# Ring-slot accounting between TensorE and ScalarE, with the first row block taken out of the steady-state loops of the four compute engines

A Trainium2 kernel in raw Bass, reviewed for correctness before it was run.

## The reference

~~~python
import numpy as np
import jax
import jax.numpy as jnp
def _softmax(x, axis=-1):
    return jax.nn.softmax(x, axis=axis)
def _gelu(x):
    return jax.nn.gelu(x, approximate=True)
def _silu(x):
    return jax.nn.silu(x)
def _sigmoid(x):
    return jax.nn.sigmoid(x)
def _layernorm(x, axis=-1, eps=1e-05):
    m = jnp.mean(x, axis=axis, keepdims=True)
    v = jnp.var(x, axis=axis, keepdims=True)
    return (x - m) / jnp.sqrt(v + eps)
def _scatter_add(tgt, idx, src, axis=0):
    return tgt.at[idx].add(src)
def _segment_sum(src, seg, n):
    return jax.ops.segment_sum(src, seg, n)
kernel_name = 'mk_adj_preln_d1_adj_r2_b22382'
def setup_inputs(seed: int=0):
    np.random.seed(seed)
    _w = jnp.asarray
    def _rec_inputs():
        import jax
        import jax.numpy as jnp
        _gk = jax.random.key(seed)
        x = -0.0005963 + 1.001 * jax.random.normal(jax.random.fold_in(_gk, 1), (2048, 256), jnp.float32)
        _a = jax.random.bernoulli(jax.random.fold_in(_gk, 2), 0.0078125, (2048, 2048))
        _a = jnp.logical_or(_a, jnp.swapaxes(_a, -1, -2))
        _a = jnp.logical_or(_a, jnp.eye(2048, dtype=bool))
        _af = _a.astype(jnp.float32)
        adj = _af
        return (x, adj)
    x, adj = _rec_inputs()
    def _L0_gnn_setup():
        import jax, jax.numpy as jnp
        import numpy as np
        N = 3072
        D_IN = 256
        D_OUT = 256
        DENSITY = 0.005
        key = jax.random.key(seed)
        ks = jax.random.split(key, 12)
        x = jax.random.normal(ks[0], (N, D_IN), dtype=jnp.float32)
        adj_a = (jax.random.uniform(ks[1], (N, N)) < DENSITY).astype(jnp.float32)
        adj_b = (jax.random.uniform(ks[2], (N, N)) < DENSITY).astype(jnp.float32)
        W_sa = jax.random.normal(ks[3], (D_IN, D_OUT), dtype=jnp.float32) * (1.414 / np.sqrt(D_IN + D_OUT))
        a_sa = jax.random.normal(ks[4], (1, 2 * D_OUT), dtype=jnp.float32) * (1.414 / np.sqrt(1 + 2 * D_OUT))
        stdv = 1.0 / np.sqrt(D_OUT)
        W_gcnb = jax.random.uniform(ks[5], (D_IN, D_OUT), minval=-stdv, maxval=stdv, dtype=jnp.float32)
        b_gcnb = jax.random.uniform(ks[6], (D_OUT,), minval=-stdv, maxval=stdv, dtype=jnp.float32)
        s = 1.0 / np.sqrt(2 * D_IN)
        Wa = jax.random.uniform(ks[7], (1, 2 * D_IN), minval=-s, maxval=s, dtype=jnp.float32)
        ba = jax.random.uniform(ks[8], (1,), minval=-s, maxval=s, dtype=jnp.float32)
        Wb = jax.random.uniform(ks[9], (1, 2 * D_IN), minval=-s, maxval=s, dtype=jnp.float32)
        bb = jax.random.uniform(ks[10], (1,), minval=-s, maxval=s, dtype=jnp.float32)
        return {'x': x, 'adj_a': adj_a, 'adj_b': adj_b, 'W_sa': W_sa, 'a_sa': a_sa, 'W_gcnb': W_gcnb, 'b_gcnb': b_gcnb, 'Wa': Wa, 'ba': ba, 'Wb': Wb, 'bb': bb}
    _L0_gnn_all = _L0_gnn_setup()
    _L0_gnn_in = {k: v for k, v in _L0_gnn_all.items() if k in ('W_sa', 'a_sa', 'W_gcnb', 'b_gcnb', 'Wa', 'ba', 'Wb', 'bb')}
    del _L0_gnn_all
    return {'x': x, 'adj': adj, 'L0_gnn_W_sa': _L0_gnn_in['W_sa'], 'L0_gnn_a_sa': _L0_gnn_in['a_sa'], 'L0_gnn_W_gcnb': _L0_gnn_in['W_gcnb'], 'L0_gnn_b_gcnb': _L0_gnn_in['b_gcnb'], 'L0_gnn_Wa': _L0_gnn_in['Wa'], 'L0_gnn_ba': _L0_gnn_in['ba'], 'L0_gnn_Wb': _L0_gnn_in['Wb'], 'L0_gnn_bb': _L0_gnn_in['bb']}
def reference(x, adj, L0_gnn_W_sa, L0_gnn_a_sa, L0_gnn_W_gcnb, L0_gnn_b_gcnb, L0_gnn_Wa, L0_gnn_ba, L0_gnn_Wb, L0_gnn_bb):
    import jax
    import jax.numpy as jnp
    def _L0_gnn_ref(x, adj_a, adj_b, W_sa, a_sa, W_gcnb, b_gcnb, Wa, ba, Wb, bb):
        import jax, jax.numpy as jnp
        import numpy as np
        N = 3072
        D_IN = 256
        D_OUT = 256
        DENSITY = 0.005
        type_sum_a = adj_a @ x
        type_sum_b = adj_b @ x
        attn_a = jax.nn.sigmoid(jnp.concatenate([type_sum_a, x], axis=1) @ Wa.T + ba)
        attn_b = jax.nn.sigmoid(jnp.concatenate([type_sum_b, x], axis=1) @ Wb.T + bb)
        h = x @ W_sa
        Hd = h.shape[1]
        s_left = h @ a_sa[0, :Hd]
        s_right = h @ a_sa[0, Hd:]
        scores = s_left[:, None] + s_right[None, :]
        e = jnp.where(adj_a != 0, jnp.exp(-jax.nn.leaky_relu(scores, 0.01)), 0.0)
        attn = e / (jnp.sum(e, axis=1, keepdims=True) + 1e-05)
        x_a = attn @ h
        x_b = adj_b @ (x @ W_gcnb) + b_gcnb
        return jax.nn.sigmoid(attn_a * x_a + attn_b * x_b)
    h = jnp.maximum(_layernorm(x, axis=-1), 0.0)
    x = x + _L0_gnn_ref(h, adj, adj, L0_gnn_W_sa, L0_gnn_a_sa, L0_gnn_W_gcnb, L0_gnn_b_gcnb, L0_gnn_Wa, L0_gnn_ba, L0_gnn_Wb, L0_gnn_bb)
    return x
_drawn_inputs = setup_inputs
def setup_inputs(seed=0):
    import zlib
    import numpy as np
    out = dict(_drawn_inputs(seed))
    spreads = {}
    factors = {'L0_gnn_W_sa': 22.263, 'L0_gnn_a_sa': 40.735, 'L0_gnn_b_gcnb': 46.802, 'L0_gnn_Wa': 4.748}
    for name, (base, spread) in spreads.items():
        noise = np.random.default_rng([zlib.crc32(name.encode()), seed]).standard_normal(out[name].shape)
        drawn = base * np.exp(spread * noise) if base else spread * noise
        out[name] = jnp.asarray(drawn.astype(out[name].dtype))
    for name, factor in factors.items():
        out[name] = (out[name] * factor).astype(out[name].dtype)
    return out
~~~

## The kernel before

This version passed the check below.

~~~python
import concourse.bass as bass
from concourse import mybir
from contextlib import ExitStack
P = 128
def graph_layer(nc, x, adj, w_sa, a_sa, w_gcnb, b_gcnb, wa, ba, wb, bb, out):
    f32, f32r, i32 = mybir.dt.float32, mybir.dt.float32r, mybir.dt.int32
    ALU, ACT = mybir.AluOpType, mybir.ActivationFunctionType
    N, D = x.shape
    LN_EPS, DEN_EPS, SLOPE = 1e-5, 1e-5, 0.01
    DC = D // P
    JB = N // P
    GROUP = 4
    GROUPS = JB // GROUP
    GW = GROUP * P
    RB = 2
    ROWS = RB * P
    BLOCKS = N // ROWS
    TB = 2
    TW = TB * P
    TILES = N // TW
    LOAD = 2
    LOADS = TILES // LOAD
    SUM = D + 2
    GATE = D
    SELF = D + 2
    CAT = D + 6
    RING = 4
    ERING = 2
    STAGE_AHEAD = 4
    AHEAD = 2
    UNITS = 1 + 2 * GROUP
    FIRST = AHEAD + 1
    assert TILES % RING == 0 and AHEAD < RING and N == BLOCKS * ROWS
    with ExitStack() as ctx:
        def sb(name, shape, dt=f32):
            return ctx.enter_context(nc.sbuf_tensor(name, [P] + shape, dt))
        def sem(name):
            return ctx.enter_context(nc.semaphore(name))
        ident = sb("ident", [P])
        x_sb = sb("x_sb", [JB, D])
        stats = sb("stats", [JB, 6])
        mean_var = sb("mean_var", [JB, 2])
        std = sb("std", [JB])
        rstd = sb("rstd", [JB])
        xn = sb("xn", [2, GROUP, D])
        hnT_hi = sb("hnT_hi", [2, DC, GW], f32r)
        hnT_lo = sb("hnT_lo", [2, DC, GW], f32r)
        w_sa_sb = sb("w_sa_sb", [DC, D])
        w_sa_hi = sb("w_sa_hi", [DC, D], f32r)
        w_sa_lo = sb("w_sa_lo", [DC, D], f32r)
        w_cat = sb("w_cat", [DC, CAT])
        w_cat_hi = sb("w_cat_hi", [DC, CAT], f32r)
        w_cat_lo = sb("w_cat_lo", [DC, CAT], f32r)
        gate_rows = sb("gate_rows", [D])
        a_all = sb("a_all", [2 * D])
        b_all = sb("b_all", [D])
        bias4 = sb("bias4", [4])
        dot_junk = sb("dot_junk", [D])
        neg_v = sb("neg_v", [DC, 2])
        neg_vl_hi = sb("neg_vl_hi", [DC, P], f32r)
        neg_vl_lo = sb("neg_vl_lo", [DC, P], f32r)
        neg_sl = sb("neg_sl", [N])
        own = sb("own", [JB, 4])
        g_hi = sb("g_hi", [JB, SUM], f32r)
        g_lo = sb("g_lo", [JB, SUM], f32r)
        h_hi = sb("h_hi", [JB, SUM], f32r)
        h_lo = sb("h_lo", [JB, SUM], f32r)
        adj_sb = sb("adj_sb", [LOADS, RB, LOAD * TW])
        score = sb("score", [RING, TB, ROWS])
        e = sb("e", [ERING, TB, ROWS])
        adjT = sb("adjT", [RING, TB, ROWS], f32r)
        e_hi = sb("e_hi", [RING, TB, ROWS], f32r)
        e_lo = sb("e_lo", [RING, TB, ROWS], f32r)
        adj_sum = sb("adj_sum", [RB, SUM])
        att_sum = sb("att_sum", [RB, SUM])
        logit = sb("logit", [RB, 2])
        exp_neg = sb("exp_neg", [RB, 2])
        one_plus = sb("one_plus", [RB, 2])
        gate = sb("gate", [RB, 2])
        den = sb("den", [RB])
        inv_den = sb("inv_den", [RB])
        att_scale = sb("att_scale", [RB])
        conv = sb("conv", [RB, D])
        att = sb("att", [RB, D])
        mixed = sb("mixed", [RB, D])
        sig = sb("sig", [RB, D])
        y = sb("y", [RB, D])
        bank = [ctx.enter_context(nc.psum_tensor(f"bank{i}", [P, 512], f32)) for i in range(8)]
        adj_acc, att_acc = bank[0:RB], bank[RB:2 * RB]
        staged = [bank[4 + i][:, :].rearrange("p (b r) -> p b r", b=TB) for i in range(RING)]
        x_loaded = [sem(f"x_loaded{g}") for g in range(GROUPS)]
        weights_loaded = sem("weights_loaded")
        rows_loaded = sem("rows_loaded")
        adj_loaded = [sem(f"adj_loaded{q}") for q in range(LOADS)]
        ident_cleared = sem("ident_cleared")
        ident_ready = sem("ident_ready")
        consts_ready = sem("consts_ready")
        dve_steps = sem("dve_steps")
        var_ready = sem("var_ready")
        std_ready = sem("std_ready")
        xn_ready = sem("xn_ready")
        gate_cols_ready = sem("gate_cols_ready")
        w_cat_ready = sem("w_cat_ready")
        w_hi_ready = sem("w_hi_ready")
        w_lo_ready = sem("w_lo_ready")
        v_ready = sem("v_ready")
        xn_transposed = sem("xn_transposed")
        hnT_hi_ready = sem("hnT_hi_ready")
        hnT_lo_ready = sem("hnT_lo_ready")
        unit_done = sem("unit_done")
        unit_hi_taken = sem("unit_hi_taken")
        unit_lo_taken = sem("unit_lo_taken")
        negsum_ready = sem("negsum_ready")
        arg_ready = sem("arg_ready")
        exp_ready = sem("exp_ready")
        e_zeroed = sem("e_zeroed")
        tile_transposed = sem("tile_transposed")
        adjT_ready = sem("adjT_ready")
        e_ready = sem("e_ready")
        e_hi_ready = sem("e_hi_ready")
        e_lo_ready = sem("e_lo_ready")
        slots_free = sem("slots_free")
        adj_sum_taken = [sem(f"adj_sum_taken{r}") for r in range(RB)]
        att_sum_taken = [sem(f"att_sum_taken{r}") for r in range(RB)]
        logit_ready = sem("logit_ready")
        exp_neg_ready = sem("exp_neg_ready")
        den_ready = sem("den_ready")
        inv_den_ready = sem("inv_den_ready")
        one_plus_ready = sem("one_plus_ready")
        gate_ready = sem("gate_ready")
        att_scale_ready = sem("att_scale_ready")
        conv_ready = sem("conv_ready")
        att_ready = sem("att_ready")
        mixed_ready = sem("mixed_ready")
        tanh_ready = sem("tanh_ready")
        sig_ready = sem("sig_ready")
        y_ready = sem("y_ready")
        stored = sem("stored")
        def lo_units(n):
            return n - (n + UNITS - 1) // UNITS
        ALL_UNITS = GROUPS * UNITS
        def apart(engine, value):
            value = value if isinstance(value, int) else engine.to_reg(value)
            engine.wait_ge(ident_ready, 1)
            return value
        def steps_of_body(s, ahead):
            return [(s, t) for t in range(ahead, TILES)] + [(s + 1, t) for t in range(ahead)]
        def after(s, t):
            return (s, t + 1) if t + 1 < TILES else (s + 1, 0)
        x_rows = x.rearrange("(g b p) d -> g p b d", p=P, b=GROUP)
        adj_rows = adj.rearrange("(s r p) j -> s p r j", p=P, r=RB)
        out_rows = out.rearrange("(s r p) d -> s p r d", p=P, r=RB)
        block = ctx.enter_context(nc.Block())
        @block.sync
        def _(sp):
            for g in range(GROUPS):
                sp.dma_start(x_sb[:, g * GROUP:(g + 1) * GROUP, :], x_rows[g]).then_inc(x_loaded[g], 16)
            def load(s, q):
                cols = slice(q * LOAD * TW, (q + 1) * LOAD * TW)
                sp.dma_start(adj_sb[:, q, :, :], adj_rows[s, :, :, cols]).then_inc(adj_loaded[q], 16)
            def store(s):
                sp.wait_ge(y_ready, s + 1)
                sp.dma_start(out_rows[s], y[:, :, :]).then_inc(stored, 16)
            def load_block(s):
                for q in range(LOADS):
                    sp.wait_ge(tile_transposed, TILES * (s - 1) + LOAD * (q + 1))
                    load(s, q)
            for q in range(LOADS):
                load(0, q)
            load_block(1)
            with sp.Fori(2, BLOCKS) as s:
                load_block(s)
                store(s - 2)
            store(BLOCKS - 2)
            store(BLOCKS - 1)
            sp.wait_ge(stored, 16 * BLOCKS)
        @block.gpsimd
        def _(pool):
            nc.gpsimd.memset(ident[:, :], 0.0).then_inc(ident_cleared, 1)
            pool.wait_ge(ident_cleared, 1)
            nc.gpsimd.affine_select(out=ident[:, :], in_=ident[:, :], compare_op=ALU.not_equal, fill=1.0,
                                    base=0, pattern=[[-1, P]], channel_multiplier=1).then_inc(ident_ready, 1)
            nc.gpsimd.memset(h_hi[:, :, D:D + 1].bitcast(f32), 1.0)
            nc.gpsimd.memset(h_hi[:, :, D + 1:SUM].bitcast(f32), 0.0)
            nc.gpsimd.memset(h_lo[:, :, D:SUM].bitcast(f32), 0.0)
            nc.gpsimd.memset(bias4[:, 2:4], 0.0)
            nc.gpsimd.memset(w_cat[:, :, CAT - 1:CAT], 0.0).then_inc(consts_ready, 1)
            def step(s, t):
                n = s * TILES + t
                used = apart(pool, n - RING + 1)
                if not isinstance(n, int) or n >= RING:
                    pool.wait_ge(e_ready, used)
                left = neg_sl[:, bass.ds(s * ROWS, ROWS)].unsqueeze(1).broadcast_to([P, TB, ROWS])
                right = own[:, t * TB:(t + 1) * TB, 2:3].broadcast_to([P, TB, ROWS])
                nc.gpsimd.tensor_tensor(score[:, t % RING], left, right, ALU.add).then_inc(negsum_ready, 1)
                used = apart(pool, n - ERING + 1)
                if not isinstance(n, int) or n >= ERING:
                    pool.wait_ge(e_lo_ready, used)
                nc.gpsimd.memset(e[:, t % ERING], 0.0).then_inc(e_zeroed, 1)
            def finish(s):
                pool.wait_ge(adj_sum_taken[RB - 1], s + 1)
                pool.wait_ge(mixed_ready, s)
                nc.gpsimd.tensor_tensor(conv[:, :, :], adj_sum[:, :, 0:D],
                                        b_all[:, :].unsqueeze(1).broadcast_to([P, RB, D]),
                                        ALU.add).then_inc(conv_ready, 1)
                count = apart(pool, s + 1)
                pool.wait_ge(tanh_ready, count)
                nc.gpsimd.tensor_scalar(sig[:, :, :], sig[:, :, :], 0.5, 0.5, ALU.mult,
                                        ALU.add).then_inc(sig_ready, 1)
                pool.wait_ge(sig_ready, s + 1)
                pool.wait_ge(stored, 16 * s)
                nc.gpsimd.tensor_tensor(y[:, :, :], sig[:, :, :], x_sb[:, bass.ds(s * RB, RB), :],
                                        ALU.add).then_inc(y_ready, 1)
            pool.wait_ge(unit_hi_taken, ALL_UNITS)
            pool.wait_ge(unit_lo_taken, lo_units(ALL_UNITS))
            pool.wait_ge(weights_loaded, 16 * WEIGHT_LOADS)
            for t in range(FIRST):
                step(0, t)
            with pool.Fori(0, BLOCKS - 1) as s:
                for at, t in steps_of_body(s, FIRST):
                    step(at, t)
                finish(s)
            for t in range(FIRST, TILES):
                step(BLOCKS - 1, t)
            finish(BLOCKS - 1)
        @block.scalar
        def _(act):
            act.dma_start(gate_rows[0:2, :], wa.rearrange("o (h d) -> (o h) d", h=2)).then_inc(rows_loaded, 16)
            act.dma_start(gate_rows[2:4, :], wb.rearrange("o (h d) -> (o h) d", h=2)).then_inc(rows_loaded, 16)
            act.dma_start(w_sa_sb[:, :, :], w_sa.rearrange("(c p) n -> p c n", p=P)).then_inc(weights_loaded, 16)
            act.dma_start(a_all[:, :], a_sa.broadcast_to([P, 2 * D])).then_inc(weights_loaded, 16)
            act.dma_start(w_cat[:, :, 0:D], w_gcnb.rearrange("(c p) n -> p c n", p=P)).then_inc(weights_loaded, 16)
            act.dma_start(bias4[:, 0:1], ba.unsqueeze(0).broadcast_to([P, 1])).then_inc(weights_loaded, 16)
            act.dma_start(bias4[:, 1:2], bb.unsqueeze(0).broadcast_to([P, 1])).then_inc(weights_loaded, 16)
            act.dma_start(b_all[:, :], b_gcnb.unsqueeze(0).broadcast_to([P, D])).then_inc(weights_loaded, 16)
            def standard_deviation(g):
                act.wait_ge(var_ready, g + 1)
                tokens = slice(g * GROUP, (g + 1) * GROUP)
                nc.scalar.activation(std[:, tokens], mean_var[:, tokens, 1], ACT.Sqrt,
                                     bias=LN_EPS).then_inc(std_ready, 1)
            def hidden_hi(g):
                act.wait_ge(xn_transposed, g + 1)
                if g >= 2:
                    act.wait_ge(unit_done, (g - 1) * UNITS)
                for c in range(DC):
                    nc.scalar.activation(hnT_hi[:, g % 2, c, :], bank[4 + DC * (g % 2) + c][:, :],
                                         ACT.Relu).then_inc(hnT_hi_ready, 1)
            def products_hi(g):
                u = g * UNITS
                act.wait_ge(unit_done, u + 1)
                nc.scalar.activation(neg_sl[:, g * GW:(g + 1) * GW], bank[u % 4][:, :],
                                     ACT.Copy).then_inc(unit_hi_taken, 1)
                for j in range(g * GROUP, (g + 1) * GROUP):
                    u += 1
                    act.wait_ge(unit_done, u + 1)
                    nc.scalar.activation(g_hi[:, j, :], bank[u % 4][:, 0:SUM], ACT.Copy).then_inc(unit_hi_taken, 1)
                    u += 1
                    act.wait_ge(unit_done, u + 1)
                    nc.scalar.activation(h_hi[:, j, 0:D], bank[u % 4][:, 0:D], ACT.Copy).then_inc(unit_hi_taken, 1)
            standard_deviation(0)
            act.wait_ge(weights_loaded, 16 * WEIGHT_LOADS)
            nc.scalar.activation(w_sa_hi[:, :, :], w_sa_sb[:, :, :], ACT.Copy).then_inc(w_hi_ready, 1)
            act.wait_ge(w_cat_ready, 1)
            nc.scalar.activation(w_cat_hi[:, :, :], w_cat[:, :, :], ACT.Copy).then_inc(w_hi_ready, 1)
            standard_deviation(1)
            hidden_hi(0)
            standard_deviation(2)
            hidden_hi(1)
            products_hi(0)
            standard_deviation(3)
            hidden_hi(2)
            products_hi(1)
            hidden_hi(3)
            products_hi(2)
            products_hi(3)
            def exponential(s, t):
                act.wait_ge(arg_ready, s * TILES + t + 1)
                nc.scalar.activation(score[:, t % RING], score[:, t % RING], ACT.Exp).then_inc(exp_ready, 1)
            def step(s, t, last=False):
                n = s * TILES + t
                act.wait_ge(tile_transposed, n + 1)
                act.wait_ge(slots_free, n + 1)
                nc.scalar.activation(adjT[:, t % RING], staged[t % RING], ACT.Copy).then_inc(adjT_ready, 1)
                act.wait_ge(e_ready, n + 1)
                nc.scalar.activation(e_hi[:, t % RING], e[:, t % ERING], ACT.Copy).then_inc(e_hi_ready, 1)
                if not last:
                    exponential(*after(s, t))
            def finish(s):
                act.wait_ge(slots_free, RING + TILES * (s + 1))
                act.wait_ge(att_ready, s)
                for r in range(RB):
                    nc.scalar.activation(att_sum[:, r, :], att_acc[r][:, 0:SUM],
                                         ACT.Copy).then_inc(att_sum_taken[r], 1)
                act.wait_ge(logit_ready, s + 1)
                nc.scalar.activation(exp_neg[:, :, :], logit[:, :, :], ACT.Exp, scale=-1.0).then_inc(exp_neg_ready, 1)
                act.wait_ge(mixed_ready, s + 1)
                act.wait_ge(y_ready, s)
                nc.scalar.activation(sig[:, :, :], mixed[:, :, :], ACT.Tanh, scale=0.5).then_inc(tanh_ready, 1)
            exponential(0, 0)
            for t in range(AHEAD):
                step(0, t)
            with act.Fori(0, BLOCKS - 1) as s:
                for at, t in steps_of_body(s, AHEAD):
                    step(at, t)
                finish(s)
            for t in range(AHEAD, TILES):
                step(BLOCKS - 1, t, last=t == TILES - 1)
            finish(BLOCKS - 1)
        @block.vector
        def _(dve):
            links = [0]
            def link(ins):
                links[0] += 1
                ins.then_inc(dve_steps, 1)
                dve.wait_ge(dve_steps, links[0])
            def normalise(g):
                blocks = range(g * GROUP, (g + 1) * GROUP)
                dve.wait_ge(x_loaded[g], 16)
                for b in blocks:
                    last = nc.vector.bn_stats(stats[:, b, :], x_sb[:, b, :])
                link(last)
                for b in blocks:
                    last = nc.vector.bn_aggr(mean_var[:, b, :], stats[:, b, :])
                last.then_inc(var_ready, 1)
                dve.wait_ge(std_ready, g + 1)
                link(nc.vector.reciprocal(rstd[:, g * GROUP:(g + 1) * GROUP], std[:, g * GROUP:(g + 1) * GROUP]))
                if g >= 2:
                    dve.wait_ge(xn_transposed, g - 1)
                for b in blocks:
                    last = nc.vector.tensor_scalar(xn[:, g % 2, b % GROUP, :], x_sb[:, b, :], mean_var[:, b, 0:1],
                                                   rstd[:, b:b + 1], ALU.subtract, ALU.mult)
                last.then_inc(xn_ready, 1)
            def hidden_lo(g):
                for c in range(DC):
                    dve.wait_ge(hnT_hi_ready, g * DC + c + 1)
                    nc.vector.scalar_tensor_tensor(hnT_lo[:, g % 2, c, :], bank[4 + DC * (g % 2) + c][:, :], 0.0,
                                                   hnT_hi[:, g % 2, c, :].bitcast(f32), ALU.max,
                                                   ALU.subtract).then_inc(hnT_lo_ready, 1)
            def products_lo(g):
                u = g * UNITS
                for j in range(g * GROUP, (g + 1) * GROUP):
                    u += 1
                    dve.wait_ge(unit_hi_taken, u + 1)
                    nc.vector.tensor_tensor(g_lo[:, j, :], bank[u % 4][:, 0:SUM], g_hi[:, j, :].bitcast(f32),
                                            ALU.subtract)
                    nc.vector.tensor_tensor(own[:, j, :], bank[u % 4][:, SELF:CAT], bias4[:, :],
                                            ALU.add).then_inc(unit_lo_taken, 1)
                    u += 1
                    dve.wait_ge(unit_hi_taken, u + 1)
                    nc.vector.tensor_tensor(h_lo[:, j, 0:D], bank[u % 4][:, 0:D], h_hi[:, j, 0:D].bitcast(f32),
                                            ALU.subtract).then_inc(unit_lo_taken, 1)
            normalise(0)
            dve.wait_ge(weights_loaded, 16 * WEIGHT_LOADS)
            for c in range(DC):
                for k in range(2):
                    link(nc.vector.tensor_tensor_reduce(out=dot_junk[:, :], in0=w_sa_sb[:, c, :],
                                                        in1=a_all[:, k * D:(k + 1) * D], scale=-1.0, scalar=0.0,
                                                        op0=ALU.mult, op1=ALU.add,
                                                        accum_out=neg_v[:, c, k:k + 1]))
            neg_vl = neg_v[:, :, 0:1].broadcast_to([P, DC, P])
            link(nc.vector.tensor_copy(neg_vl_hi[:, :, :], neg_vl))
            nc.vector.tensor_tensor(neg_vl_lo[:, :, :], neg_vl, neg_vl_hi[:, :, :].bitcast(f32),
                                    ALU.subtract).then_inc(v_ready, 1)
            dve.wait_ge(consts_ready, 1)
            nc.vector.tensor_copy(w_cat[:, :, SELF + 2:SELF + 3], neg_v[:, :, 1:2])
            dve.wait_ge(gate_cols_ready, 1)
            nc.vector.tensor_copy(w_cat[:, :, GATE:GATE + 4].rearrange("p c (h w) -> p c h w", h=2),
                                  bank[3][:, 0:4 * DC].rearrange("p (c w h) -> p c h w", c=DC, w=2)
                                  ).then_inc(w_cat_ready, 1)
            normalise(1)
            dve.wait_ge(w_hi_ready, 2)
            nc.vector.tensor_tensor(w_sa_lo[:, :, :], w_sa_sb[:, :, :], w_sa_hi[:, :, :].bitcast(f32), ALU.subtract)
            nc.vector.tensor_tensor(w_cat_lo[:, :, :], w_cat[:, :, :], w_cat_hi[:, :, :].bitcast(f32),
                                    ALU.subtract).then_inc(w_lo_ready, 1)
            hidden_lo(0)
            normalise(2)
            hidden_lo(1)
            products_lo(0)
            normalise(3)
            hidden_lo(2)
            products_lo(1)
            hidden_lo(3)
            products_lo(2)
            products_lo(3)
            def argument(s, t):
                dve.wait_ge(negsum_ready, s * TILES + t + 1)
                nc.vector.scalar_tensor_tensor(score[:, t % RING], score[:, t % RING], SLOPE, score[:, t % RING],
                                               ALU.mult, ALU.min).then_inc(arg_ready, 1)
            def step(s, t, last=False):
                n = s * TILES + t
                count = apart(dve, n + 1)
                dve.wait_ge(exp_ready, count)
                dve.wait_ge(e_zeroed, count)
                dve.wait_ge(adjT_ready, count)
                nc.vector.copy_predicated(e[:, t % ERING], staged[t % RING].bitcast(i32),
                                          score[:, t % RING]).then_inc(e_ready, 1)
                if not last:
                    argument(*after(s, t))
                dve.wait_ge(e_hi_ready, n + 1)
                nc.vector.tensor_tensor(e_lo[:, t % RING], e[:, t % ERING], e_hi[:, t % RING].bitcast(f32),
                                        ALU.subtract).then_inc(e_lo_ready, 1)
            def finish(s):
                dve.wait_ge(slots_free, RING + TILES * (s + 1))
                dve.wait_ge(conv_ready, s)
                for r in range(RB):
                    nc.vector.tensor_copy(adj_sum[:, r, :], adj_acc[r][:, 0:SUM]).then_inc(adj_sum_taken[r], 1)
                for r in range(RB):
                    dve.wait_ge(adj_sum_taken[r], s + 1)
                nc.vector.tensor_tensor(logit[:, :, :], adj_sum[:, :, GATE:GATE + 2],
                                        own[:, bass.ds(s * RB, RB), 0:2], ALU.add).then_inc(logit_ready, 1)
                for r in range(RB):
                    dve.wait_ge(att_sum_taken[r], s + 1)
                nc.vector.tensor_scalar(den[:, :], att_sum[:, :, D], DEN_EPS, None, ALU.add).then_inc(den_ready, 1)
                dve.wait_ge(den_ready, s + 1)
                nc.vector.reciprocal(inv_den[:, :], den[:, :]).then_inc(inv_den_ready, 1)
                dve.wait_ge(exp_neg_ready, s + 1)
                nc.vector.tensor_scalar(one_plus[:, :, :], exp_neg[:, :, :], 1.0, None,
                                        ALU.add).then_inc(one_plus_ready, 1)
                dve.wait_ge(one_plus_ready, s + 1)
                nc.vector.reciprocal(gate[:, :, :], one_plus[:, :, :]).then_inc(gate_ready, 1)
                dve.wait_ge(gate_ready, s + 1)
                dve.wait_ge(inv_den_ready, s + 1)
                nc.vector.tensor_tensor(att_scale[:, :], gate[:, :, 0], inv_den[:, :],
                                        ALU.mult).then_inc(att_scale_ready, 1)
                dve.wait_ge(att_scale_ready, s + 1)
                for r in range(RB):
                    last = nc.vector.tensor_scalar(att[:, r, :], att_sum[:, r, 0:D], att_scale[:, r:r + 1], None,
                                                   ALU.mult)
                last.then_inc(att_ready, 1)
                dve.wait_ge(att_ready, s + 1)
                dve.wait_ge(conv_ready, s + 1)
                dve.wait_ge(tanh_ready, s)
                for r in range(RB):
                    last = nc.vector.scalar_tensor_tensor(mixed[:, r, :], conv[:, r, :], gate[:, r, 1:2], att[:, r, :],
                                                          ALU.mult, ALU.add)
                last.then_inc(mixed_ready, 1)
            argument(0, 0)
            for t in range(AHEAD):
                step(0, t)
            with dve.Fori(0, BLOCKS - 1) as s:
                for at, t in steps_of_body(s, AHEAD):
                    step(at, t)
                finish(s)
            for t in range(AHEAD, TILES):
                step(BLOCKS - 1, t, last=t == TILES - 1)
            finish(BLOCKS - 1)
        @block.tensor
        def _(pe):
            pe.sem_inc(slots_free, RING)
            pe.wait_ge(ident_ready, 1)
            pe.wait_ge(rows_loaded, 32)
            for c in range(DC):
                last = nc.tensor.transpose(bank[3][:, 4 * c:4 * c + 4], gate_rows[0:4, c * P:(c + 1) * P],
                                           ident[0:4, 0:4])
            last.then_inc(gate_cols_ready, 1)
            def transpose_tokens(g):
                pe.wait_ge(xn_ready, g + 1)
                if g >= 2:
                    pe.wait_ge(hnT_hi_ready, DC * (g - 1))
                    pe.wait_ge(hnT_lo_ready, DC * (g - 1))
                for c in range(DC):
                    for b in range(GROUP):
                        last = nc.tensor.transpose(bank[4 + DC * (g % 2) + c][:, b * P:(b + 1) * P],
                                                   xn[:, g % 2, b, c * P:(c + 1) * P], ident[:, :])
                last.then_inc(xn_transposed, 1)
            def free_bank(u):
                if u >= 4:
                    pe.wait_ge(unit_hi_taken, u - 3)
                    pe.wait_ge(unit_lo_taken, lo_units(u - 3))
            def split_product(dst, stationary, moving):
                (s_hi, s_lo), (m_hi, m_lo) = stationary, moving
                for c in range(DC):
                    for i, (lhs, rhs) in enumerate(((s_hi, m_hi), (s_hi, m_lo), (s_lo, m_hi))):
                        last = nc.tensor.matmul(dst, lhs[:, c, :], rhs[:, c, :], start=c == 0 and i == 0,
                                                stop=c == DC - 1 and i == 2)
                return last
            def products(g):
                pe.wait_ge(hnT_hi_ready, DC * (g + 1))
                pe.wait_ge(hnT_lo_ready, DC * (g + 1))
                u = g * UNITS
                free_bank(u)
                split_product(bank[u % 4][:, :], (neg_vl_hi, neg_vl_lo),
                              (hnT_hi[:, g % 2], hnT_lo[:, g % 2])).then_inc(unit_done, 1)
                for b in range(GROUP):
                    cols = slice(b * P, (b + 1) * P)
                    tokens = (hnT_hi[:, g % 2, :, cols], hnT_lo[:, g % 2, :, cols])
                    u += 1
                    free_bank(u)
                    split_product(bank[u % 4][:, 0:CAT], tokens, (w_cat_hi, w_cat_lo)).then_inc(unit_done, 1)
                    u += 1
                    free_bank(u)
                    split_product(bank[u % 4][:, 0:D], tokens, (w_sa_hi, w_sa_lo)).then_inc(unit_done, 1)
            transpose_tokens(0)
            transpose_tokens(1)
            pe.wait_ge(v_ready, 1)
            pe.wait_ge(w_hi_ready, 2)
            pe.wait_ge(w_lo_ready, 1)
            products(0)
            transpose_tokens(2)
            products(1)
            transpose_tokens(3)
            products(2)
            products(3)
            def transpose_tile(s, t):
                n = s * TILES + t
                pe.wait_ge(adj_loaded[t // LOAD], 16 * (s + 1))
                if not isinstance(n, int) or n >= RING:
                    pe.wait_ge(e_ready, n - RING + 1)
                for b in range(TB):
                    for r in range(RB):
                        c0 = (t % LOAD) * TW + b * P
                        last = nc.tensor.transpose(staged[t % RING][:, b, r * P:(r + 1) * P],
                                                   adj_sb[:, t // LOAD, r, c0:c0 + P], ident[:, :])
                last.then_inc(tile_transposed, 1)
            def sum_tile(s, t):
                n = s * TILES + t
                pe.wait_ge(adjT_ready, n + 1)
                pe.wait_ge(e_hi_ready, n + 1)
                pe.wait_ge(e_lo_ready, n + 1)
                for r in range(RB):
                    if t == 0:
                        pe.wait_ge(adj_sum_taken[r], s)
                        pe.wait_ge(att_sum_taken[r], s)
                    rows = slice(r * P, (r + 1) * P)
                    for b in range(TB):
                        j = t * TB + b
                        first, final = t == 0 and b == 0, t == TILES - 1 and b == TB - 1
                        a = adjT[:, t % RING, b, rows]
                        nc.tensor.matmul(adj_acc[r][:, 0:SUM], a, g_hi[:, j, :], start=first, stop=False)
                        nc.tensor.matmul(adj_acc[r][:, 0:SUM], a, g_lo[:, j, :], start=False, stop=final)
                        hi, lo = e_hi[:, t % RING, b, rows], e_lo[:, t % RING, b, rows]
                        nc.tensor.matmul(att_acc[r][:, 0:SUM], hi, h_hi[:, j, :], start=first, stop=False)
                        nc.tensor.matmul(att_acc[r][:, 0:SUM], hi, h_lo[:, j, :], start=False, stop=False)
                        last = nc.tensor.matmul(att_acc[r][:, 0:SUM], lo, h_hi[:, j, :], start=False, stop=final)
                last.then_inc(slots_free, 1)
            pe.wait_ge(consts_ready, 1)
            pe.wait_ge(hnT_hi_ready, DC * GROUPS)
            pe.wait_ge(hnT_lo_ready, DC * GROUPS)
            for t in range(STAGE_AHEAD):
                transpose_tile(0, t)
            pe.wait_ge(unit_hi_taken, ALL_UNITS)
            pe.wait_ge(unit_lo_taken, lo_units(ALL_UNITS))
            with pe.Fori(0, BLOCKS - 1) as s:
                for t in range(TILES):
                    transpose_tile(*((s, t + STAGE_AHEAD) if t + STAGE_AHEAD < TILES else (s + 1, t + STAGE_AHEAD - TILES)))
                    sum_tile(s, t)
            for t in range(TILES):
                if t + STAGE_AHEAD < TILES:
                    transpose_tile(BLOCKS - 1, t + STAGE_AHEAD)
                sum_tile(BLOCKS - 1, t)
WEIGHT_LOADS = 6
_INS = ['x', 'adj', 'L0_gnn_W_sa', 'L0_gnn_a_sa', 'L0_gnn_W_gcnb', 'L0_gnn_b_gcnb', 'L0_gnn_Wa', 'L0_gnn_ba',
        'L0_gnn_Wb', 'L0_gnn_bb']
def kernel(**inputs):
    import numpy as _np
    import concourse.bacc as _bacc
    from concourse import mybir as _mybir
    from concourse.bass_utils import run_bass_kernel_spmd as _run
    nc = _bacc.Bacc("TRN2", target_bir_lowering=False, num_devices=1)
    arrays, args = {}, []
    for name in _INS:
        a = _np.ascontiguousarray(inputs[name])
        arrays[f"in_{name}_dram"] = a
        args.append(nc.dram_tensor(f"in_{name}_dram", a.shape, _mybir.dt.from_np(a.dtype), kind="ExternalInput").ap())
    args.append(nc.dram_tensor("out_0_dram", inputs['x'].shape, _mybir.dt.float32, kind="ExternalOutput").ap())
    graph_layer(nc, *args)
    r = _run(nc, [arrays], core_ids=[0])
    return r.results[0]["out_0_dram"]
~~~

## The change

The semaphore `slots_free`, which TensorE seeded with `RING` credits, becomes `tile_summed`, which starts at zero and counts finished tiles. Block 0 is emitted ahead of each compute engine's `Fori`, so the first trips need neither seeded credit nor waits on zero. Inside the loops a wait can then name the tile or block whose work must be over. TensorE's loop body and its tail become one function, `sum_block`, used for the first, middle and last blocks.

~~~diff
--- before.py
+++ after.py
@@ -118,9 +118,9 @@
         adjT_ready = sem("adjT_ready")
         e_ready = sem("e_ready")
         e_hi_ready = sem("e_hi_ready")
         e_lo_ready = sem("e_lo_ready")
-        slots_free = sem("slots_free")
+        tile_summed = sem("tile_summed")
         adj_sum_taken = [sem(f"adj_sum_taken{r}") for r in range(RB)]
         att_sum_taken = [sem(f"att_sum_taken{r}") for r in range(RB)]
         logit_ready = sem("logit_ready")
         exp_neg_ready = sem("exp_neg_ready")
@@ -138,8 +138,10 @@
         stored = sem("stored")
         def lo_units(n):
             return n - (n + UNITS - 1) // UNITS
         ALL_UNITS = GROUPS * UNITS
+        def later(s):
+            return not isinstance(s, int) or s > 0
         def apart(engine, value):
             value = value if isinstance(value, int) else engine.to_reg(value)
             engine.wait_ge(ident_ready, 1)
             return value
@@ -198,26 +200,31 @@
                     pool.wait_ge(e_lo_ready, used)
                 nc.gpsimd.memset(e[:, t % ERING], 0.0).then_inc(e_zeroed, 1)
             def finish(s):
                 pool.wait_ge(adj_sum_taken[RB - 1], s + 1)
-                pool.wait_ge(mixed_ready, s)
+                if later(s):
+                    pool.wait_ge(mixed_ready, s)
                 nc.gpsimd.tensor_tensor(conv[:, :, :], adj_sum[:, :, 0:D],
                                         b_all[:, :].unsqueeze(1).broadcast_to([P, RB, D]),
                                         ALU.add).then_inc(conv_ready, 1)
                 count = apart(pool, s + 1)
                 pool.wait_ge(tanh_ready, count)
                 nc.gpsimd.tensor_scalar(sig[:, :, :], sig[:, :, :], 0.5, 0.5, ALU.mult,
                                         ALU.add).then_inc(sig_ready, 1)
                 pool.wait_ge(sig_ready, s + 1)
-                pool.wait_ge(stored, 16 * s)
+                if later(s):
+                    pool.wait_ge(stored, 16 * s)
                 nc.gpsimd.tensor_tensor(y[:, :, :], sig[:, :, :], x_sb[:, bass.ds(s * RB, RB), :],
                                         ALU.add).then_inc(y_ready, 1)
             pool.wait_ge(unit_hi_taken, ALL_UNITS)
             pool.wait_ge(unit_lo_taken, lo_units(ALL_UNITS))
             pool.wait_ge(weights_loaded, 16 * WEIGHT_LOADS)
             for t in range(FIRST):
                 step(0, t)
-            with pool.Fori(0, BLOCKS - 1) as s:
+            for at, t in steps_of_body(0, FIRST):
+                step(at, t)
+            finish(0)
+            with pool.Fori(1, BLOCKS - 1) as s:
                 for at, t in steps_of_body(s, FIRST):
                     step(at, t)
                 finish(s)
             for t in range(FIRST, TILES):
@@ -278,29 +285,35 @@
                 nc.scalar.activation(score[:, t % RING], score[:, t % RING], ACT.Exp).then_inc(exp_ready, 1)
             def step(s, t, last=False):
                 n = s * TILES + t
                 act.wait_ge(tile_transposed, n + 1)
-                act.wait_ge(slots_free, n + 1)
+                if not isinstance(n, int) or n >= RING:
+                    act.wait_ge(tile_summed, n - RING + 1)
                 nc.scalar.activation(adjT[:, t % RING], staged[t % RING], ACT.Copy).then_inc(adjT_ready, 1)
                 act.wait_ge(e_ready, n + 1)
                 nc.scalar.activation(e_hi[:, t % RING], e[:, t % ERING], ACT.Copy).then_inc(e_hi_ready, 1)
                 if not last:
                     exponential(*after(s, t))
             def finish(s):
-                act.wait_ge(slots_free, RING + TILES * (s + 1))
-                act.wait_ge(att_ready, s)
+                act.wait_ge(tile_summed, TILES * (s + 1))
+                if later(s):
+                    act.wait_ge(att_ready, s)
                 for r in range(RB):
                     nc.scalar.activation(att_sum[:, r, :], att_acc[r][:, 0:SUM],
                                          ACT.Copy).then_inc(att_sum_taken[r], 1)
                 act.wait_ge(logit_ready, s + 1)
                 nc.scalar.activation(exp_neg[:, :, :], logit[:, :, :], ACT.Exp, scale=-1.0).then_inc(exp_neg_ready, 1)
                 act.wait_ge(mixed_ready, s + 1)
-                act.wait_ge(y_ready, s)
+                if later(s):
+                    act.wait_ge(y_ready, s)
                 nc.scalar.activation(sig[:, :, :], mixed[:, :, :], ACT.Tanh, scale=0.5).then_inc(tanh_ready, 1)
             exponential(0, 0)
             for t in range(AHEAD):
                 step(0, t)
-            with act.Fori(0, BLOCKS - 1) as s:
+            for at, t in steps_of_body(0, AHEAD):
+                step(at, t)
+            finish(0)
+            with act.Fori(1, BLOCKS - 1) as s:
                 for at, t in steps_of_body(s, AHEAD):
                     step(at, t)
                 finish(s)
             for t in range(AHEAD, TILES):
@@ -399,10 +412,11 @@
                 dve.wait_ge(e_hi_ready, n + 1)
                 nc.vector.tensor_tensor(e_lo[:, t % RING], e[:, t % ERING], e_hi[:, t % RING].bitcast(f32),
                                         ALU.subtract).then_inc(e_lo_ready, 1)
             def finish(s):
-                dve.wait_ge(slots_free, RING + TILES * (s + 1))
-                dve.wait_ge(conv_ready, s)
+                dve.wait_ge(tile_summed, TILES * (s + 1))
+                if later(s):
+                    dve.wait_ge(conv_ready, s)
                 for r in range(RB):
                     nc.vector.tensor_copy(adj_sum[:, r, :], adj_acc[r][:, 0:SUM]).then_inc(adj_sum_taken[r], 1)
                 for r in range(RB):
                     dve.wait_ge(adj_sum_taken[r], s + 1)
@@ -428,26 +442,29 @@
                                                    ALU.mult)
                 last.then_inc(att_ready, 1)
                 dve.wait_ge(att_ready, s + 1)
                 dve.wait_ge(conv_ready, s + 1)
-                dve.wait_ge(tanh_ready, s)
+                if later(s):
+                    dve.wait_ge(tanh_ready, s)
                 for r in range(RB):
                     last = nc.vector.scalar_tensor_tensor(mixed[:, r, :], conv[:, r, :], gate[:, r, 1:2], att[:, r, :],
                                                           ALU.mult, ALU.add)
                 last.then_inc(mixed_ready, 1)
             argument(0, 0)
             for t in range(AHEAD):
                 step(0, t)
-            with dve.Fori(0, BLOCKS - 1) as s:
+            for at, t in steps_of_body(0, AHEAD):
+                step(at, t)
+            finish(0)
+            with dve.Fori(1, BLOCKS - 1) as s:
                 for at, t in steps_of_body(s, AHEAD):
                     step(at, t)
                 finish(s)
             for t in range(AHEAD, TILES):
                 step(BLOCKS - 1, t, last=t == TILES - 1)
             finish(BLOCKS - 1)
         @block.tensor
         def _(pe):
-            pe.sem_inc(slots_free, RING)
             pe.wait_ge(ident_ready, 1)
             pe.wait_ge(rows_loaded, 32)
             for c in range(DC):
                 last = nc.tensor.transpose(bank[3][:, 4 * c:4 * c + 4], gate_rows[0:4, c * P:(c + 1) * P],
@@ -517,9 +534,9 @@
                 pe.wait_ge(adjT_ready, n + 1)
                 pe.wait_ge(e_hi_ready, n + 1)
                 pe.wait_ge(e_lo_ready, n + 1)
                 for r in range(RB):
-                    if t == 0:
+                    if t == 0 and later(s):
                         pe.wait_ge(adj_sum_taken[r], s)
                         pe.wait_ge(att_sum_taken[r], s)
                     rows = slice(r * P, (r + 1) * P)
                     for b in range(TB):
@@ -531,24 +548,27 @@
                         hi, lo = e_hi[:, t % RING, b, rows], e_lo[:, t % RING, b, rows]
                         nc.tensor.matmul(att_acc[r][:, 0:SUM], hi, h_hi[:, j, :], start=first, stop=False)
                         nc.tensor.matmul(att_acc[r][:, 0:SUM], hi, h_lo[:, j, :], start=False, stop=False)
                         last = nc.tensor.matmul(att_acc[r][:, 0:SUM], lo, h_hi[:, j, :], start=False, stop=final)
-                last.then_inc(slots_free, 1)
+                last.then_inc(tile_summed, 1)
             pe.wait_ge(consts_ready, 1)
             pe.wait_ge(hnT_hi_ready, DC * GROUPS)
             pe.wait_ge(hnT_lo_ready, DC * GROUPS)
             for t in range(STAGE_AHEAD):
                 transpose_tile(0, t)
             pe.wait_ge(unit_hi_taken, ALL_UNITS)
             pe.wait_ge(unit_lo_taken, lo_units(ALL_UNITS))
-            with pe.Fori(0, BLOCKS - 1) as s:
+            def sum_block(s):
                 for t in range(TILES):
-                    transpose_tile(*((s, t + STAGE_AHEAD) if t + STAGE_AHEAD < TILES else (s + 1, t + STAGE_AHEAD - TILES)))
+                    if t + STAGE_AHEAD < TILES:
+                        transpose_tile(s, t + STAGE_AHEAD)
+                    elif not isinstance(s, int) or s + 1 < BLOCKS:
+                        transpose_tile(s + 1, t + STAGE_AHEAD - TILES)
                     sum_tile(s, t)
-            for t in range(TILES):
-                if t + STAGE_AHEAD < TILES:
-                    transpose_tile(BLOCKS - 1, t + STAGE_AHEAD)
-                sum_tile(BLOCKS - 1, t)
+            sum_block(0)
+            with pe.Fori(1, BLOCKS - 1) as s:
+                sum_block(s)
+            sum_block(BLOCKS - 1)
 WEIGHT_LOADS = 6
 _INS = ['x', 'adj', 'L0_gnn_W_sa', 'L0_gnn_a_sa', 'L0_gnn_W_gcnb', 'L0_gnn_b_gcnb', 'L0_gnn_Wa', 'L0_gnn_ba',
         'L0_gnn_Wb', 'L0_gnn_bb']
 def kernel(**inputs):
~~~

## The check

The check is the build for the chip, then a run in the instruction-level simulator with its race detector on. The run must end, and the outputs must be finite and agree with the reference within bounds. The ways it can end:

A. it passes
B. a data race: two accesses to the same memory (SBUF, PSUM or DRAM) that nothing orders, a PSUM bank conflict among them
C. a semaphore race: a wait that different increments can meet, or an increment or clear that is not ordered with a wait and can change what the wait sees
D. deadlock or hang: instructions wait on each other for ever, whether the build finds the cycle, the simulator stops, or the run times out
E. NaN or inf turns up in an output or on the way
F. wrong values: finite, but they differ from the reference by more than the check allows
G. a read of memory that was never written or still holds another tile's data, or an access out of bounds
H. the build refuses the kernel: no space, an operand or instruction that the hardware rules do not allow, or a check of the builder such as low-precision accumulation
I. the chip stops the program with an error

## The review, before the run

With these shapes `TILES` = 8, `BLOCKS` = 8, `RING` = 4, `ERING` = 2, `AHEAD` = 2, `FIRST` = 3 and `STAGE_AHEAD` = 4.

**Ring of `adjT`, `e_hi`, `e_lo` (least trusted place).** ScalarE writes `adjT` and `e_hi`, VectorE writes `e_lo`, and TensorE reads all three. Tile n reuses the slot of tile n-4, so n-3 tiles must have been summed. The old wait was `slots_free >= n + 1` with 4 seeded. The new one is `act.wait_ge(tile_summed, n - RING + 1)`, the same threshold.
- For n = 0..3 the wait is skipped, and those slots have no earlier reader.
- n = 4 waits for 1, and n = 9 (last of the peeled body) waits for 6.
- The loop starts at s = 1, t = 2, so n = 10 waits for 7. No register value goes negative; with s = 0 the first value would have been -1.
- `e_lo` is covered because VectorE waits for `e_hi_ready`, which follows the same ScalarE wait.

**Block end.** `RING + TILES * (s + 1)` becomes `TILES * (s + 1)` on ScalarE and VectorE. TensorE increments once per `sum_tile`, on its last matmul, so block 0 ends at 8 and block 7 at 64. No use of `slots_free` remains, and `tile_summed` has one producer in program order.

**Trip coverage.**
- GpSimd: (0,0..2), peeled (0,3..7) and (1,0..2), `finish(0)`. `Fori(1, 7)` gives s = 1..6 and reaches (7,2). The tail is (7,3..7) and `finish(7)`.
- ScalarE and VectorE: the same with 2 in place of 3. `after(0, 7)` gives (1, 0), and `last` is set only on (7, 7).
- TensorE: tiles 0..3 are staged first. `sum_block(0)` stages 4..7 and (1,0..3), each loop trip stages the next block's first four, and `sum_block(7)` stops at `s + 1 < BLOCKS`. That makes 64 transposes and 64 sums.

**Skipped waits.** Each wait dropped by `later(s)` had the value 0 at block 0 (`mixed_ready`, `stored`, `att_ready`, `y_ready`, `conv_ready`, `tanh_ready`, `adj_sum_taken`, `att_sum_taken`). A wait for zero orders nothing. From s = 1 all of them are back: in these loops `s` is not an `int`, and in block 7 it is an `int` with `s > 0`.

**PSUM.** Before `sum_block(0)` TensorE still waits for `unit_hi_taken` and `unit_lo_taken` in full, so banks 0..3 are drained. Later blocks wait for both `taken` semaphores per row block before the `start` matmul. The Trainium skill's PSUM page requires different engines to be kept apart per bank and quadrant, and these waits do so. Banks 4..7 are rewritten after `e_ready`, and VectorE's read there follows `adjT_ready`, so ScalarE's read is over too.

**DMA.** SP is unchanged. `load_block(1)` needs `tile_transposed` 2, 4, 6, 8, which TensorE reaches by t = 3 of block 0. `transpose_tile(1, 0)` waits for `adj_loaded[0] >= 32`, which that load supplies. Reloads of one `adj_loaded[q]` wait for the transposes of the previous load, so increments cannot mix. `stored` has one transfer in flight at a time, because the next `y` waits for `16 * s`.

**Deadlock.** `finish(0)` on GpSimd needs `adj_sum_taken` and `tanh_ready`. These need `sum_tile(0, 7)`, which follows `transpose_tile(1, 3)` and its `e_ready >= 8`. ScalarE and VectorE issue steps through (1,1), and GpSimd through (1,2), before `finish(0)`, as they did in the former first trip. `store(0)` comes after `load_block(2)`, whose condition is 16 transposes. GpSimd needs that store only in `finish(1)`. No cycle appears.

**Build.** Integer arguments to `step`, `finish` and `bass.ds` were already used in the tail, and `n - RING + 1` was already a register wait on TensorE. ScalarE keeps the same number of register waits per loop trip. Semaphore count, SBUF use and arithmetic are unchanged. The only growth is in instruction count.

**Numerics and uninitialised reads.** Operand order, `start` flags and split precision are unchanged. `e` is still cleared before each predicated copy.

Chances: A 93%, B 2%, C 1%, D 1.5%, E 0.3%, F 0.5%, G 0.5%, H 1%, I 0.2%.

Forecast: A

## The result

The version passed the check.

## Which parts matter

Each of these was run through the same check:

- the change without its part at lines 202 to 219 (from `pool.wait_ge(mixed_ready, s)`) of the kernel before: passed the check

## Why

The counts below use `TILES` = 8, `BLOCKS` = 8, `RING` = 4 and `AHEAD` = 2.

**Ring slots.** ScalarE rewrites the `adjT` and `e_hi` slots of tile n-4 for tile n. What protects TensorE's earlier reads is `act.wait_ge(tile_summed, n - RING + 1)`. The old threshold was `n + 1` on a semaphore seeded with 4, so the two conditions are equal.

`last.then_inc(tile_summed, 1)` sits on the final matmul of `sum_tile`. The TensorE page of the Trainium skill states that matmuls complete in program order, so this one increment covers every read of the slot. `e_lo` is covered at one remove: VectorE first waits for `e_hi_ready`, which ScalarE signals only after passing the ring wait.

A threshold of `n - RING` would have broken this. Tile 4 would wait for 0, and `tile_transposed` does not help: in `sum_block(0)`, at t = 0, TensorE issues `transpose_tile(0, 4)` before `sum_tile(0, 0)`. ScalarE could then overwrite slot 0 under the matmuls that read it (not run).

**First trips.** Tiles 0 to 3 have no earlier reader, and `if not isinstance(n, int) or n >= RING:` drops their wait. On ScalarE the peel also keeps the loop's register values positive. A loop from s = 0 would begin at t = 2 with n = 2 and ask for -1; from s = 1 it begins with n = 10 and asks for 7. What a wait for -1 would do is not run.

**End of block.** With no seed, `act.wait_ge(tile_summed, TILES * (s + 1))` and the same wait on VectorE ask for 8 at block 0 and 64 at block 7, exactly what TensorE supplies.

Had the old `RING +` stayed, `finish(0)` would have asked for 12. On TensorE, `sum_tile(0, 7)` brings the count to 8, and the next sum, `sum_tile(1, 0)`, stands behind `pe.wait_ge(adj_sum_taken[r], s)`. On VectorE that increment comes after the `tile_summed` wait in `finish(0)`. VectorE would wait for TensorE's ninth sum and TensorE for VectorE's copy: a deadlock (not run).

**Accumulator banks.** From block 1 on, the `start` matmul waits for both `adj_sum_taken[r]` and `att_sum_taken[r]`. Block 0 skips these under `later(s)`, where the value was 0 and ordered nothing. There the older waits for `unit_hi_taken` and `unit_lo_taken` still stand before `sum_block(0)`, so banks 0 to 3 have been drained of the set-up products.

**Trip coverage.** On GpSimd, ScalarE and VectorE the opening steps, the peeled body, `Fori(1, BLOCKS - 1)` and the tail together give 64 tile steps and eight `finish` calls, as before. On TensorE the four tiles staged first and the calls of `sum_block` give 64 transposes and 64 sums. Peeling while leaving the loop at 0 would have run block 0 twice on that engine and thrown off its tile and block counts (not run).

**The run with a part left out.** Lines 202 to 219 hold GpSimd's two guarded waits and its peel. Without them the check still passed. GpSimd executes the same compute instructions in the same order either way; what differs is waits for zero, register operations and loop control. Its loop from s = 0 starts at n = 3, where `n - RING + 1` is 0, so no negative value arises. That part is therefore not needed for the check to pass.

The evidence does not settle whether the peels on ScalarE, VectorE and TensorE, or their `later(s)` guards, are each needed. None of these was left out in a run.

## On a chip

The pass covers order and values in the simulator, and nothing shown is a run on a chip or a timing. The PSUM page of the Trainium skill says that two engines accessing the same bank and quadrant at the same time raise an error on hardware without stalling, so the semaphore chains on banks 0 to 7 carry that burden there. Reading the code turned up no access to these banks outside those chains.

## The review in hindsight

The forecast was right. The deciding step was putting the old and new ring thresholds side by side with numbers: "The old wait was `slots_free >= n + 1` with 4 seeded", against `n - RING + 1`, then checking n = 4, n = 9 and n = 10. The second was the block-end count of 8 to 64 with one producer.

The remark that a ScalarE loop from s = 0 would have begun at -1 gives a reason in the code for the peel on that engine. The review did not say that GpSimd's peel has no such reason, since its loop would begin at n = 3 with a threshold of 0. The run without lines 202 to 219 agrees with that reading. This is an omission of detail and did not affect the forecast.

The review dismissed the skipped waits by listing the semaphores and noting that each value was 0 at block 0. That is sufficient, and for the two on GpSimd the run with them restored also passed.

## What to carry to other kernels

When a semaphore loses its seed, rewrite every wait on it by the same amount, and compare old and new thresholds at the first reuse, at the loop's first trip and at the end of a block. When first trips are peeled, list the step sequence of each engine before and after, and compute the smallest register value a loop wait can take. A `wait_ge` for zero is met from the start, so dropping it takes away no ordering that the semaphore gave; check that the value really is zero on each trip where the wait is dropped. Here restoring GpSimd's zero waits together with its unpeeled loop passed as well.
